# A change to a kernel

A Trainium2 kernel in Tile for eight cores. Each change is traced through the code before it is run; then its result is given, and at the end why.

## The inputs

From the reference program:

~~~python
kernel_name = 'mk_prb_d1_jaxref_r4_d07222'
~~~

The reference program's inputs, by name, type and shape, before any split over the cores:

~~~text
L0_attn_h_t: bfloat16 [8, 1024, 256]
L0_attn_W_DQ: bfloat16 [256, 32]
L0_attn_b_DQ: bfloat16 [32]
L0_attn_W_UQ: bfloat16 [32, 1024]
L0_attn_b_UQ: bfloat16 [1024]
L0_attn_W_DKV: bfloat16 [256, 32]
L0_attn_b_DKV: bfloat16 [32]
L0_attn_W_UK: bfloat16 [32, 1024]
L0_attn_b_UK: bfloat16 [1024]
L0_attn_W_UV: bfloat16 [32, 1024]
L0_attn_b_UV: bfloat16 [1024]
L0_attn_W_QR: bfloat16 [32, 256]
L0_attn_b_QR: bfloat16 [256]
L0_attn_W_KR: bfloat16 [256, 32]
L0_attn_b_KR: bfloat16 [32]
L0_attn_W_O: bfloat16 [1024, 256]
L0_attn_b_O: bfloat16 [256]
L0_ffn_g_info: bfloat16 [12, 2, 256]
L0_ffn_W_qkv: bfloat16 [256, 768]
L0_ffn_W_proj: bfloat16 [256, 256]
L0_ffn_b_proj: bfloat16 [256]
~~~

## The kernel

This version passes the check below. Parts that the changes do not touch are left out, as marked.

~~~python
import math
import concourse.bass as bass
import concourse.tile as tile
from concourse import mybir
from concourse.masks import make_identity
F32 = mybir.dt.float32
F16 = mybir.dt.float16
BF16 = mybir.dt.bfloat16
I32 = mybir.dt.int32
AF = mybir.ActivationFunctionType
ALU = mybir.AluOpType
AX = mybir.AxisListType
NT = 8
NH = 8
FH = 16
SCALE = 1.0 / math.sqrt(160.0)
EPS = 1e-5
EB = 20
SHIFT = 20.0
SLOT = 904.0
def input_shard_spec():
    return {"L0_attn_h_t": (("core_a", "core_b", "hbm"), None, None)}
def kernel(tc, ins, outs):
    nc = tc.nc
    I = lambda n: ins["L0_attn_" + n]
    J = lambda n: ins["L0_ffn_" + n]
    out = outs[0]
    import contextlib
    with contextlib.ExitStack() as st:
# ... lines 30 to 33 left out
        ps_m = st.enter_context(tc.psum_pool(name="ps_m", bufs=3))
        ps_a = st.enter_context(tc.psum_pool(name="ps_a", bufs=1))
        PE, ACT, DVE = mybir.EngineType.PE, mybir.EngineType.Activation, mybir.EngineType.DVE
        first = contextlib.ExitStack()
        first.enter_context(tc.manual_schedule(engines={PE, ACT}))
        def psm(shape, dt=F32):
            return ps_m.tile(shape, dt, tag="mx", name="mx")
        def psa(shape, dt=F32):
            return ps_a.tile(shape, dt, tag="acc", name="acc")
        x_sb = cp.tile([128, NT, 256], BF16, name="x_sb")
# ... lines 44 to 48 left out
        wqkv = cp.tile([128, 2, 768], BF16, name="wqkv")
        nc.sync.dma_start(out=wqkv[:], in_=J("W_qkv").rearrange("(k p) d -> p k d", p=128))
        eps_t = cp.tile([128, 1], F32, name="eps_t")
        nc.vector.memset(eps_t[:], EPS)
        warm = cp.tile([128, 1], F32, name="warm")
        nc.scalar.activation(out=warm[:], in_=eps_t[:], func=AF.Sqrt)
        wt0 = ep.tile([128, 2, 1024], BF16, tag="E", bufs=EB, name="wt0")
        wt1 = ep.tile([128, 2, 1024], BF16, tag="E", bufs=EB, name="wt1")
# ... lines 57 to 64 left out
        wcat = cp.tile([128, 2, 160], BF16, name="wcat")
        for i, n in enumerate(("W_DKV", "W_KR", "W_DKV", "W_KR", "W_DQ")):
            nc.sync.dma_start(out=wcat[:, :, 32 * i:32 * i + 32], in_=I(n).rearrange("(k p) d -> p k d", p=128))
        qg = cp.tile([128, 256], BF16, name="qg")
        nc.sync.dma_start(out=qg[:], in_=J("g_info")[0, 0:1, :].broadcast_to([128, 256]))
        bkv = cp.tile([128, 1], BF16, name="bkv")
        for i, n in enumerate(("b_DKV", "b_KR", "b_DKV", "b_KR")):
            nc.sync.dma_start(out=bkv[32 * i:32 * i + 32, :], in_=I(n).rearrange("(d o) -> d o", o=1))
        bdq = cp.tile([32, 1], BF16, name="bdq")
        nc.sync.dma_start(out=bdq[:], in_=I("b_DQ").rearrange("(d o) -> d o", o=1))
        bkvr = cp.tile([1, 32], BF16, name="bkvr")
        nc.sync.dma_start(out=bkvr[:], in_=I("b_DKV").rearrange("(o d) -> o d", o=1))
        wo = ep.tile([128, NH, 256], BF16, tag="E", bufs=EB, name="wo")
        nc.sync.dma_start(out=wo[:], in_=I("W_O").rearrange("(h p) d -> p h d", p=128))
        wpj = cp.tile([128, 2, 256], BF16, name="wpj")
        nc.sync.dma_start(out=wpj[:], in_=J("W_proj").rearrange("(k p) d -> p k d", p=128))
        brow = cp.tile([1, 2, 256], BF16, name="brow")
        nc.sync.dma_start(out=brow[:, 0, :], in_=I("b_O").rearrange("(o d) -> o d", o=1))
        nc.sync.dma_start(out=brow[:, 1, :], in_=J("b_proj").rearrange("(o d) -> o d", o=1))
        id16 = cp.tile([128, 128], F16, name="id16")
        make_identity(nc, id16[:])
        wqp = cp.tile([128, 2, 2, FH, 32], BF16, name="wqp")
        nc.gpsimd.memset(wqp[:].bitcast(F32), 0.0)
        idb = cp.tile([128, 128], BF16, name="idb")
        make_identity(nc, idb[:])
        id32 = cp.tile([128, 128], F32, name="id32")
        make_identity(nc, id32[:])
        ones = cp.tile([1, 128], F16, name="ones")
        nc.vector.memset(ones[:], 1.0)
        oneb = cp.tile([1, 128], BF16, name="oneb")
        nc.vector.memset(oneb[:], 1.0)
        mEO = cp.tile([128, 2], F32, name="mEO")
# ... lines 97 to 99 left out
        mv = cp.tile([128, NT, 2], F32, name="mv")
        std = cp.tile([128, NT], F32, name="std")
        rstd = cp.tile([128, NT], F32, name="rstd")
        nmr = cp.tile([128, NT], F32, name="nmr")
        xn = ep.tile([128, NT, 256], F16, tag="E", bufs=EB, name="xn")
        xnT = cp.tile([128, 2, 1024], F16, name="xnT")
        for n in range(NT):
            stt = wp.tile([128, 6], F32, tag="bn", bufs=4, name="bn")
            nc.vector.bn_stats(out=stt[:], in_=x_sb[:, n, :])
            nc.vector.bn_aggr(out=mv[:, n, :], in_=stt[:])
        c1 = cp.tile([128, 1], F32, name="c1")
# ... lines 111 to 113 left out
        cEO = cp.tile([128, 2], F32, name="cEO")
# ... lines 115 to 119 left out
        for n in (0, 1, 2, 3, 4, 5, 6, 7):
            eng = nc.vector if n in (0, 1, 2, 6) else nc.gpsimd
            eng.tensor_scalar(out=xn[:, n, :], in0=x_sb[:, n, :], scalar1=rstd[:, n:n + 1],
                              scalar2=nmr[:, n:n + 1], op0=ALU.mult, op1=ALU.add)
        def wq_pad(g, qk):
            nc.gpsimd.tensor_copy(
                out=wqp[:, qk, :, 4 * g:4 * g + 4, 0:16],
                in_=wqkv[:, :, qk * 256 + 64 * g:qk * 256 + 64 * g + 64].rearrange("p k (h d) -> p k h d", d=16))
        wq_pad(0, 1)
        wq_pad(0, 0)
        uqT = cp.tile([128, NH, 34], BF16, name="uqT")
        ukT = cp.tile([128, NH, 34], BF16, name="ukT")
        uvT = cp.tile([128, NH, 34], BF16, name="uvT")
        aw = cp.tile([33, NH, 64], F16, name="aw")
        nw = cp.tile([128, 2, 256], F16, name="nw")
        biasb = cp.tile([128, 256], F16, name="biasb")
        def f_wT(src, dst, r):
            p = psm([128, NH, 34], BF16)
            for h in range(NH):
                nc.tensor.transpose(out=p[:, h, 0:r], in_=src[0:r, h * 128:(h + 1) * 128], identity=idb[0:r, 0:r])
            nc.scalar.copy(out=dst[:, :, 0:r], in_=p[:, :, 0:r])
        def f_aw():
            p = psm([33, NH, 32])
            for h in range(NH):
                nc.tensor.matmul(out=p[:, h, :], lhsT=uqT[:, h, 0:33], rhs=ukT[:, h, 0:32], start=True, stop=True)
            nc.vector.tensor_scalar(out=aw[:, :, 0:32], in0=p[:], scalar1=SCALE, scalar2=None, op0=ALU.mult)
            nc.gpsimd.tensor_scalar(out=aw[:, :, 32:64], in0=wqr[0:33, 0:256].rearrange("p (h d) -> p h d", d=32),
                                    scalar1=SCALE, scalar2=0.0, op0=ALU.mult, op1=ALU.add)
        def f_nw(c):
            p = psm([128, 256])
            for j in range(4):
                h = 4 * c + j
                nc.tensor.matmul(out=p[32 * j:32 * j + 32, :], lhsT=uvT[:, h, 0:32], rhs=wo[:, h, :],
                                 start=True, stop=True)
            nc.vector.tensor_copy(out=nw[:, c, :], in_=p[:])
        def f_biasb():
            p = psm([128, 256])
            for h in range(NH):
                nc.tensor.matmul(out=p[:], lhsT=uvT[:, h, 32:33].broadcast_to([128, 128]), rhs=wo[:, h, :], start=(h == 0),
                                 stop=False)
            for i in range(2):
                nc.tensor.matmul(out=p[:], lhsT=oneb[:], rhs=brow[:, i, :], start=False, stop=(i == 1))
            nc.vector.tensor_copy(out=biasb[:], in_=p[:])
        def tr_quarter(u):
            pt = psm([128, 2, 256], F16)
            for j in range(2):
                for k in range(2):
                    nc.tensor.transpose(out=pt[:, k, j * 128:(j + 1) * 128],
                                        in_=xn[:, 2 * u + j, k * 128:(k + 1) * 128], identity=id16[:])
            nc.vector.tensor_copy(out=xnT[:, :, u * 256:(u + 1) * 256], in_=pt[:])
        qT = cp.tile([128, 4, 1024], F16, name="qT")
        kE = cp.tile([128, 4, 1024], F16, name="kE")
        kO = cp.tile([128, 4, 1024], F16, name="kO")
        def ffn_qk(g, qk, lo, w, act=False, dst=None, pool=psm, pm=False):
            sl = slice(lo, lo + w)
            q_, e_, o_ = dst or (qT[:, g, :], kE[:, g, :], kO[:, g, :])
            p = pool([128, 512])
            for k in range(2):
                nc.tensor.matmul(out=p[:, 0:w], lhsT=wqp[:, qk, k, 4 * g:4 * g + 4, :], rhs=xnT[:, k, sl],
                                 start=(k == 0), stop=(k == 1))
            if qk == 0:
                nc.vector.tensor_scalar(out=q_[:, sl], in0=p[:, 0:w], scalar1=c1[:], scalar2=None, op0=ALU.add)
            else:
                if pm:
                    kt = wp.tile([128, 256], F16, tag="kt", name="kt")
                    nc.vector.tensor_copy(out=kt[:], in_=p[:, 0:w])
                    for i, o in enumerate((e_, o_)):
                        nc.gpsimd.tensor_scalar(out=o[:, sl], in0=kt[:], scalar1=mEO[:, i:i + 1],
                                                scalar2=cEO[:, i:i + 1], op0=ALU.mult, op1=ALU.add)
                    return
                nc.vector.tensor_scalar(out=e_[:, sl], in0=p[:, 0:w], scalar1=mEO[:, 0:1], scalar2=cEO[:, 0:1],
                                        op0=ALU.mult, op1=ALU.add)
                if act:
                    nc.scalar.activation(out=o_[:, sl], in_=p[:, 0:w], func=AF.Identity, scale=mEO[:, 1:2],
                                         bias=cEO[:, 1:2])
                else:
                    nc.vector.tensor_scalar(out=o_[:, sl], in0=p[:, 0:w], scalar1=mEO[:, 1:2], scalar2=cEO[:, 1:2],
                                            op0=ALU.mult, op1=ALU.add)
        stage = {}
        def f_up(qk, u):
            if not stage:
                stage[0] = ep.tile([128, 2, 1024], F16, tag="E", bufs=EB, name="stage")
            p = psm([128, 256])
            for k in range(2):
                nc.tensor.matmul(out=p[:], lhsT=wqkv[:, k, qk * 256 + 128:qk * 256 + 256], rhs=xnT[:, k, u * 256:u * 256 + 256],
                                 start=(k == 0), stop=(k == 1))
            nc.vector.tensor_copy(out=stage[0][:, qk, u * 256:u * 256 + 256], in_=p[:])
        def f_fill(i):
            g = 2 + i % 2
            t, a = ((kE, cEO[:, 0:1]), (kO, cEO[:, 1:2]), (qT, c1[:]))[i // 2]
            nc.gpsimd.tensor_scalar(out=t[:, g, :], in0=wqp[:, 0].rearrange("p k h d -> p (k h d)"), scalar1=0.0, scalar2=a, op0=ALU.mult, op1=ALU.add)
        def f_sc(qk):
            for h in range(8):
                t = qT if qk == 0 else kO if h % 2 else kE
                j = 32 * (h % 4)
                nc.sync.dma_start(out=t[j:j + 16, 2 + h // 4, :], in_=stage[0][16 * h:16 * h + 16, qk, :])
        def quarter(u):
            tr_quarter(u)
            f_wT(wuq, uqT, 33)
            f_wT(wuk, ukT, 32)
            ffn_qk(0, 1, 256 * u, 256, act=(u == 0))
            ffn_qk(0, 0, 256 * u, 256)
            f_wT(wuv, uvT, 33)
        def ffn_block(chunks):
            return [("f", g, c, kp, eo) for g in range(4) for c in chunks for kp in range(4) for eo in range(2)]
        def mla_block(q0, nq):
            nk = 512 // nq
            return [("m", q0, nq, hp, k0, nk) for hp in range(4) for k0 in range(0, NT, nk)]
        seq = (ffn_block((0, 1)) + ffn_block((2,)) + mla_block(0, 256) + ffn_block((3,))[:16] + mla_block(256, 256) +
               ffn_block((3,))[16:] + mla_block(512, 256) + mla_block(768, 128) + mla_block(896, 128))
        E = {}
        S = {}
        def s_half(m):
            if m % 2 == 0:
                E[m // 2] = ep.tile([128, 2, 1024], BF16, tag="E", bufs=EB, name="E")
            et = E[m // 2]
            chain = seq[m][0] == "m" and seq[m][2] == 256 and seq[m][4] >= 4
            if not chain:
                S[m % 2] = ps_s.tile([128, 1024], F32, tag="s", name="s")
            sc = S[m % 2]
            if seq[m][0] == "f":
                _, g, c, kp, eo = seq[m]
                kk = kE if eo == 0 else kO
                v = sc[:].rearrange("p (j b q) -> p j b q", j=2, b=2)
                for b in range(2):
                    kb = 2 * kp + b
                    for j in range(2):
                        nc.tensor.matmul(out=v[:, j, b, :], lhsT=kk[64 * j:64 * j + 64, g, kb * 128:(kb + 1) * 128],
                                         rhs=qT[64 * j:64 * j + 64, g, c * 256:(c + 1) * 256], start=True, stop=True)
                nc.scalar.activation(out=et[:, m % 2, :], in_=sc[:], func=AF.Exp, scale=0.25)
            else:
                _, q0, nq, hp, k0, nk = seq[m]
                v = sc[:].rearrange("p (j b q) -> p j b q", j=2, b=nk)
                kk, ko = (kd, 512) if chain else (k2, 0)
                if not chain:
                    for j in range(2):
                        rs = slice(64 * j, 64 * j + 64)
                        nc.tensor.matmul(out=v[:, j, :, :], lhsT=oneK[rs, :],
                                         rhs=mq[rs, hp, None, q0 % 512:q0 % 512 + nq].broadcast_to([64, nk, nq]),
                                         start=True, stop=False, skip_group_check=True)
                for i in range(nk):
                    ks = slice((k0 + i) * 128 - ko, (k0 + i + 1) * 128 - ko)
                    for j in range(2):
                        rs = slice(64 * j, 64 * j + 64)
                        nc.tensor.matmul(out=v[:, j, i, :], lhsT=kk[rs, ks], rhs=q2[rs, hp, q0:q0 + nq],
                                         start=False, stop=True, skip_group_check=True)
                nc.scalar.activation(out=et[:, m % 2, :], in_=sc[:], func=AF.Exp)
        accs = {}
        zall = cp.tile([128, 16, 4, 2, 2], F32, name="zall")
        def av_ffn(m):
            _, g, c, kp, eo = seq[m]
            et = E[m // 2][:, eo, :].rearrange("p (j b q) -> p j b q", j=2, b=2)
            first = kp == 0 and eo == 0
            last = kp == 3 and eo == 1
            if first:
                accs["a"] = psa([128, 512])
            acc = accs["a"][:, 0:272].rearrange("p (h q s d) -> p h q s d", h=4, q=2, s=2)
            for b in range(2):
                kb = 2 * kp + b
                for j in range(2):
                    hd = 2 * j + eo
                    for qb in range(2):
                        nc.tensor.matmul(out=acc[:, hd, qb, :, :], lhsT=et[:, j, b, qb * 128:(qb + 1) * 128],
                                         rhs=va[:, kb, 4 * g + hd, :, :],
                                         start=(first and b == 0 and j == 0 and qb == 0),
                                         stop=(last and b == 1 and j == 1 and qb == 1), skip_group_check=True)
            if eo == 1:
                E.pop(m // 2)
            if last:
                return norm_ffn(g, c)
            return None
        def out_of_psum(w):
            f = wp.tile([128, 272], F32, tag="fa", bufs=3, name="fa")
            nc.vector.tensor_copy(out=f[:, 0:w], in_=accs["a"][:, 0:w])
            return f
        def norm_ffn(g, c):
            fs = out_of_psum(272)[:].rearrange("p (h q s d) -> p h q s d", h=4, q=2, s=2)
            z = zall[:, 4 * g + c, :, :, :]
            nc.gpsimd.tensor_copy(out=z, in_=fs[:, :, :, :, 16])
            zc = wp.tile([128, 4, 2, 2], F32, tag="zc", name="zc")
            nc.gpsimd.tensor_scalar(out=zc[:], in0=fs[:, :, :, :, 16], scalar1=1e-30, scalar2=0.0, op0=ALU.max, op1=ALU.add)
            def norm():
                zr = wp.tile([128, 4, 2, 2], F32, tag="zr", name="zr")
                nc.vector.reciprocal(out=zr[:], in_=zc[:])
                nc.gpsimd.tensor_tensor(out=zr[:], in0=zr[:],
                                        in1=selq[:, None, 2 * c:2 * c + 2, :].broadcast_to([128, 4, 2, 2]), op=ALU.mult)
                o1 = wp.tile([128, 4, 2, 2, 16], F32, tag="o1", name="o1")
                nc.gpsimd.tensor_tensor(out=o1[:], in0=fs[:, :, :, :, 0:16],
                                        in1=zr[:, :, :, :, None].broadcast_to([128, 4, 2, 2, 16]), op=ALU.mult)
                nc.gpsimd.tensor_tensor(
                    out=of[:, 2 * c:2 * c + 2, 64 * g:64 * g + 64].rearrange("p q (h d) -> p h q d", d=16),
                    in0=o1[:, :, :, 0, :], in1=o1[:, :, :, 1, :], op=ALU.add)
            return norm
        uns = {}
        def av_mla(m):
            _, q0, nq, hp, k0, nk = seq[m]
# ... lines 316 to 319 left out
            if hp == 0 and k0 == 0:
                uns[q0] = wp.tile([128, 2, 256], F16, tag="un", bufs=5, name="un")
# ... lines 322 to 331 left out
            if m % 2 == 1:
                E.pop(m // 2)
            if not last:
                return None
            hq = hp // 2
            eng = nc.gpsimd if m < 191 else nc.vector
            ft = out_of_psum(w)
            fs = ft[:, 0:w].rearrange("p (h q d) -> p h q d", h=4, q=nb)
            def norm():
                zr = wp.tile([128, 4, nb], F32, tag="zr2", name="zr2")
                nc.vector.reciprocal(out=zr[:], in_=fs[:, :, :, 32])
                eng.tensor_tensor(
                    out=uns[q0][:, 0:nb, 128 * hq:128 * hq + 128].rearrange("p q (h d) -> p h q d", d=32),
                    in0=fs[:, :, :, 0:32], in1=zr[:, :, :, None].broadcast_to([128, 4, nb, 32]), op=ALU.mult)
            return q0, nb, hq, norm
        def rsqrt(x, shape, tag, eng):
            y = cp.tile(shape, F32, name=tag + "y")
            t = cp.tile(shape, F32, name=tag + "t")
# ... lines 350 to 359 left out
        wg = cp.tile([128, 2, 48], F16, name="wg")
        ss = cp.tile([128, NT, FH], F32, name="ss")
        vraw = cp.tile([128, NT, 256], F16, name="vraw")
        bkvr16 = cp.tile([1, 48], F16, name="bkvr16")
        sims = cp.tile([128, 3, NT], F32, name="sims")
        vm = cp.tile([128, NT, 34], F16, name="vm")
        mall = cp.tile([128, 8, 2], F32, name="mall")
        selk = cp.tile([128, NT, 2], F32, name="selk")
        selq = cp.tile([128, NT, 2], F32, name="selq")
        unsel = cp.tile([128, NT, 2], F32, name="unsel")
        va = cp.tile([128, NT, FH, 2, 17], BF16, name="va")
        of = cp.tile([128, NT, 256], F16, name="of")
# ... lines 372 to 374 left out
        def f_wg0():
            qgf = wp.tile([128, 256], F32, tag="qgf", bufs=1, name="qgf")
            nc.gpsimd.tensor_tensor(out=qgf[:], in0=qg[:], in1=qg[:], op=ALU.mult)
            tmps.append(qgf)
            for k in range(2):
                tmp = wp.tile([128, 256], F32, tag="wgt", name="wgt")
                nc.gpsimd.tensor_tensor(out=tmp[:], in0=wqkv[:, k, 0:256], in1=qg[:], op=ALU.mult)
                tmps.append(tmp)
        def f_wg1():
            qss = wp.tile([128, FH], F32, tag="qss", bufs=1, name="qss")
            nc.vector.tensor_reduce(out=qss[:], in_=tmps[0][:].rearrange("p (h d) -> p h d", d=16), axis=AX.X, op=ALU.add)
            tmps.append(rsqrt(qss, [128, FH], "qg", nc.gpsimd))
            for k in range(2):
                nc.gpsimd.tensor_copy(out=wg[:, k, 16:48], in_=wcat[:, k, 0:32])
            nc.vector.memset(bkvr16[:], 0.0)
            nc.vector.tensor_copy(out=bkvr16[:, 16:48], in_=bkvr[:])
        def f_wg2():
            for k in range(2):
                tmr = wp.tile([128, FH], F32, tag="wgr", name="wgr")
                nc.vector.tensor_reduce(out=tmr[:], in_=tmps[1 + k][:].rearrange("p (h d) -> p h d", d=16), axis=AX.X, op=ALU.add)
                nc.vector.tensor_tensor(out=wg[:, k, 0:16], in0=tmr[:], in1=tmps[3][:], op=ALU.mult)
        def f_sim(n):
# ... lines 397 to 408 left out
            qv = wp.tile([128, 256], F16, tag="qv", bufs=3, name="qv")
            nc.vector.tensor_copy(out=qv[:], in_=p[:])
            sqs[n] = wp.tile([128, 256], F32, tag="sq", bufs=6, name="sq")
            nc.gpsimd.tensor_tensor(out=sqs[n][:], in0=qv[:], in1=qv[:], op=ALU.mult)
        def f_simr(n):
            nc.vector.tensor_reduce(out=ss[:, n, :], in_=sqs[n][:].rearrange("p (h d) -> p h d", d=16), axis=AX.X,
                                    op=ALU.add)
        def f_v(n):
            p = psm([128, 256])
            for k in range(2):
                nc.tensor.matmul(out=p[:], lhsT=xnT[:, k, n * 128:(n + 1) * 128], rhs=wqkv[:, k, 512:768],
                                 start=(k == 0), stop=(k == 1))
            nc.vector.tensor_copy(out=vraw[:, n, :], in_=p[:])
        rns = []
        def f_simq():
            rns.append(rsqrt(ss, [128, NT, FH], "rn", nc.gpsimd))
        def f_simx():
            pd = pdt[0]
            cs = cp.tile([128, NT, FH], F32, name="cs")
# ... lines 428 to 432 left out
            mm = cp.tile([128, 2], F32, name="mm")
# ... lines 434 to 439 left out
        mg = cp.tile([128, 2], F32, name="mg")
        m22 = cp.tile([2, 2], F32, name="m22")
        ones32 = cp.tile([2, 128], F32, name="ones32")
        mp = {}
        def f_mask0():
            nc.vector.tensor_reduce(out=mg[:], in_=mall[:].rearrange("p r f -> p f r"), axis=AX.X, op=ALU.max)
        def f_mask1():
            pt = psm([2, 128])
            nc.tensor.transpose(out=pt[:], in_=mg[:], identity=id32[:])
            m2 = cp.tile([2, 1], F32, name="m2")
            nc.vector.tensor_reduce(out=m2[:], in_=pt[:], axis=AX.X, op=ALU.max)
            nc.vector.tensor_scalar(out=m22[:], in0=id32[0:2, 0:2], scalar1=m2[:], scalar2=None, op0=ALU.mult)
        def f_mask2():
            pt = psm([128, 2])
            nc.tensor.matmul(out=pt[:], lhsT=ones32[:], rhs=m22[:], start=True, stop=True)
            ma = cp.tile([128, 2], F32, name="ma")
            nc.vector.tensor_copy(out=ma[:], in_=pt[:])
            thr = cp.tile([128, 1], F32, name="thr")
# ... lines 458 to 465 left out
            for n in range(NT):
                nc.gpsimd.tensor_copy(out=va[:, n, :, :, 16], in_=selk[:, n, None, :].broadcast_to([128, FH, 2]))
                for s in range(2):
                    eng = nc.vector if (s == 0 and (n < 2 or n % 2 == 0)) or (s == 1 and n < 1) else nc.gpsimd
                    eng.tensor_scalar(out=va[:, n, :, s, 0:16],
                                      in0=vraw[:, n, :].rearrange("p (h d) -> p h d", d=16),
                                      scalar1=selk[:, n, s:s + 1], scalar2=0.0, op0=ALU.mult, op1=ALU.add)
            nc.vector.tensor_scalar(out=unsel[:], in0=selq[:], scalar1=0.25, scalar2=None, op0=ALU.is_lt)
        k2 = cp.tile([128, 1024], F16, name="k2")
        kd = cp.tile([128, 512], F16, name="kd")
        oneK = cp.tile([128, 128], F16, name="oneK")
        mq = cp.tile([128, 4, 512], F16, name="mq")
        cq = cp.tile([33, 1024], F16, name="cq")
        q2 = cp.tile([128, 4, 1024], F16, name="q2")
        def f_memsets():
            nc.gpsimd.memset(ones32[:], 1.0)
            nc.gpsimd.memset(cq[32:33, :], 1.0)
            nc.gpsimd.memset(oneK[:].bitcast(F32), 0.0)
            for j in range(2):
                nc.gpsimd.memset(oneK[64 * j:64 * j + 1, :], 1.0)
            for i in range(4):
                nc.gpsimd.memset(mq[:, i, :].bitcast(F32), 0.0)
            nc.gpsimd.memset(vm[:, :, 32:34], 1.0)
        def f_k(u):
            sl = slice(u * 256, (u + 1) * 256)
            p = psm([128, 256])
            for k in range(2):
                nc.tensor.matmul(out=p[:], lhsT=wcat[:, k, 0:128], rhs=xnT[:, k, sl], start=(k == 0), stop=(k == 1))
            nc.vector.tensor_scalar(out=k2[:, sl], in0=p[:], scalar1=bkv[:], scalar2=None, op0=ALU.add)
            if u >= 2:
                so = slice((u - 2) * 256, (u - 1) * 256)
                nc.vector.scalar_tensor_tensor(out=kd[:, so], in0=p[:], scalar=bkv[:], in1=k2[:, so], op0=ALU.add,
                                               op1=ALU.subtract)
        def f_c(u):
            sl = slice(u * 256, (u + 1) * 256)
            p = psm([32, 256])
            for k in range(2):
                nc.tensor.matmul(out=p[:], lhsT=wcat[:, k, 128:160], rhs=xnT[:, k, sl], start=(k == 0), stop=(k == 1))
            nc.vector.tensor_scalar(out=cq[0:32, sl], in0=p[:], scalar1=bdq[:], scalar2=None, op0=ALU.add)
        def f_q(hp, c):
            sl = slice(c * 256, (c + 1) * 256)
            p = psm([128, 256])
            nc.tensor.matmul(out=p[:], lhsT=aw[:, 2 * hp:2 * hp + 2, :], rhs=cq[:, sl], start=True, stop=True)
            nc.vector.tensor_copy(out=q2[:, hp, sl], in_=p[:])
        nmT = cp.tile([NH, 512], F16, name="nmT")
        nmq = {}
        def f_max(qb, hp, t):
            if qb not in nmq:
                nmq[qb] = wp.tile([128, NH, 2], F32, tag="nm2", name="nm2")
            nm2 = nmq[qb]
            qs, ts = slice(qb * 128, qb * 128 + 128), slice(t * 512, (t + 1) * 512)
            ps = {}
            for j in range(2):
                ps[j] = psm([128, 512])
                rs = slice(64 * j, 64 * j + 64)
                nc.tensor.matmul(out=ps[j][:], lhsT=q2[rs, hp, qs], rhs=k2[rs, ts], start=True, stop=True)
            for j in range(2):
                nc.vector.tensor_reduce(out=nm2[:, 2 * hp + j, t:t + 1], in_=ps[j][:], axis=AX.X, op=ALU.max, negate=True)
        nms = {}
        def f_nm(qb):
            nms[qb] = wp.tile([128, NH], F16, tag="nm", name="nm")
            with nc.allow_low_precision(reason="softmax shift rounded to fp16"):
                nc.vector.tensor_reduce(out=nms[qb][:], in_=nmq[qb][:], axis=AX.X, op=ALU.min)
        def f_maxT(qb):
            pt = psm([NH, 128], F16)
            nc.tensor.transpose(out=pt[:], in_=nms[qb][:], identity=id16[:])
            nc.vector.tensor_copy(out=nmT[:, qb % 4 * 128:qb % 4 * 128 + 128], in_=pt[:])
        def f_maxD(c):
            dl = slice(c % 2 * 256, c % 2 * 256 + 256)
            for hp in range(4):
                for j in range(2):
                    nc.sync.dma_start(out=mq[64 * j:64 * j + 1, hp, dl], in_=nmT[2 * hp + j:2 * hp + j + 1, dl])
        flag = cp.tile([1, 1], I32, name="flag")
        gd = {}
        def f_guard1():
            g1 = ep.tile([128, 4, 256], F32, tag="E", bufs=EB, name="g1")
# ... lines 542 to 551 left out
            ok = cp.tile([128, 1], F32, name="ok")
            nc.vector.tensor_reduce(out=ok[:], in_=a, axis=AX.X, op=ALU.min)
            gd["ok"] = ok
        def f_guard2():
            pt = psm([1, 128])
            nc.tensor.transpose(out=pt[:], in_=gd["ok"][:], identity=id32[:])
            mn = cp.tile([1, 1], F32, name="mn")
            nc.vector.tensor_reduce(out=mn[:], in_=pt[:], axis=AX.X, op=ALU.min)
            nc.vector.tensor_scalar(out=flag[:], in0=mn[:], scalar1=0.5, scalar2=None, op0=ALU.is_lt)
        def f_guard3():
            bad = nc.values_load(flag[0:1, 0:1], engines=(mybir.EngineType.PE, mybir.EngineType.Activation,
                                                          mybir.EngineType.DVE))
            with tc.If(bad > 0, preferred_fallthrough_block=False):
                pA, pB = psm([128, 512]), psm([128, 512])
                mb = ep.tile([128, 2, 1024], BF16, tag="E", bufs=EB, name="mb")
                sm = ep.tile([128, 1024], F32, tag="E", bufs=EB, name="fsm")
                ee = ep.tile([128, 2, 1024], F16, tag="E", bufs=EB, name="fe")
                w = wp.tile([128, 128], F32, tag="fbw", bufs=1, name="fbw")
                sc = wp.tile([128, 4], F32, tag="fsc", bufs=1, name="fsc")
                o0 = wp.tile([128, 16], F32, tag="fo0", bufs=1, name="fo0")
# ... lines 572 to 577 left out
                for g in range(4):
                    for j in range(4):
                        rs = slice(64 * (j // 2), 64 * (j // 2) + 64)
                        kk = kO if j % 2 else kE
                        h = 4 * g + j
                        for n in range(NT):
                            for s in range(2):
# ... lines 585 to 604 left out
                                if s == 0:
                                    nc.vector.tensor_scalar(out=o0[:], in0=pB[:, 0:16], scalar1=sc[:, 3:4], scalar2=None,
                                                            op0=ALU.mult)
                                else:
                                    nc.vector.scalar_tensor_tensor(out=of[:, n, 16 * h:16 * h + 16], in0=pB[:, 0:16],
                                                                   scalar=sc[:, 3:4], in1=o0[:], op0=ALU.mult, op1=ALU.add)
        parts = {}
        ots = {}
        uts = {}
        def f_ofT(n):
            pt = psm([128, 2, 128], F16)
            for k in range(2):
                nc.tensor.transpose(out=pt[:, k, :], in_=of[:, n, k * 128:(k + 1) * 128], identity=id16[:])
            ots[n] = wp.tile([128, 2, 128], F16, tag="ot", bufs=3, name="ot")
            nc.vector.tensor_copy(out=ots[n][:], in_=pt[:])
        def f_unT(q0, qb, k):
            pt = psm([128, 128], F16)
            nc.tensor.transpose(out=pt[:], in_=uns[q0][:, qb, k * 128:(k + 1) * 128], identity=id16[:])
            uts[q0 // 128 + qb, k] = wp.tile([128, 128], F16, tag="ut", bufs=6, name="ut")
            nc.vector.tensor_copy(out=uts[q0 // 128 + qb, k][:], in_=pt[:])
        def mm_ffn(p, n):
            for k in range(2):
                nc.tensor.matmul(out=p[:], lhsT=ots[n][:, k, :], rhs=wpj[:, k, :], start=(k == 0),
                                 stop=(k == 1))
        def mm_mla(p, n):
            for k in range(2):
                nc.tensor.matmul(out=p[:], lhsT=uts[n, k][:], rhs=nw[:, k, :], start=(k == 0),
                                 stop=(k == 1))
        def f_xb(i):
            parts[i] = ep.tile([128, 4, 256], F32, tag="E", bufs=EB, name="part")
            nc.gpsimd.tensor_tensor(out=parts[i][:], in0=x_sb[:, 4 * i:4 * i + 4, :],
                                    in1=biasb[:, None, :].broadcast_to([128, 4, 256]), op=ALU.add)
        def f_part(n):
            p = psm([128, 256])
            (mm_mla if n < 4 else mm_ffn)(p, n)
            nc.vector.tensor_tensor(out=parts[n // 4][:, n % 4, :], in0=p[:], in1=parts[n // 4][:, n % 4, :], op=ALU.add)
        def f_out(n):
            p = psm([128, 256])
            (mm_ffn if n < 4 else mm_mla)(p, n)
            res = wp.tile([128, 256], BF16, tag="res", bufs=3, name="res")
            nc.vector.tensor_tensor(out=res[:], in0=p[:], in1=parts[n // 4][:, n % 4, :], op=ALU.add)
            rv = ep.tile([128, 8, 256], BF16, tag="E", bufs=EB, name="rv")
            with tc.collective(replica_groups=[list(range(8))], shared_outs=[rv[:]], sems=1) as cc:
                (recv,) = cc.sems
                cc.remote_dma_broadcast_einops(rv[:], res[:], remote_sem=recv, repeat="R p f -> S p R f")
                cc.wait_inc(recv, 16, acquire=[rv[:]])
            nc.sync.dma_start(out=out.rearrange("r (p n) d -> p r n d", n=NT)[:, :, n, :], in_=rv[:])
        class Job:
            def __init__(self, slot, dl, pe, banks, dve, f, mode=128, tol=120, key=None, after=(), gap=1, pool=0):
                self.slot, self.dl, self.pe, self.banks, self.dve, self.f, self.mode, self.tol = (
                    slot, dl, pe, banks, dve, f, mode, tol)
                self.key, self.after, self.gap, self.pool = key, after, gap, pool
            def ready(self, m):
                return (self.slot <= m and all(k in done and done[k] + self.gap <= m for k in self.after)
                        and all(avail.get(k, 0) < M["pe"] + 300 for k in self.after))
        jobs = []
        done = {}
        avail = {}
        def add(*a, **k):
            jobs.append(Job(*a, **k))
        M = dict(pe=0.0, dve=0.0, mode=64, exp=[-904.0, -904.0], bank=[0.0] * 3, acc=0.0, pool=3000.0, av=0, patience=0)
        def switch(mode):
            if M["mode"] != mode:
                M["pe"] += 109
                M["mode"] = mode
        def dve_ops(t, costs):
            for c in costs:
                M["dve"] = max(M["dve"], t + 190) + c
            return M["dve"]
        def fits(j, limit):
            t = M["pe"]
            if j.banks:
                t = max(t, sorted(M["bank"])[j.banks - 1] + 140)
                if t - M["pe"] > M["patience"]:
                    return False
            sw = 0 if M["mode"] == j.mode or not j.pe else 109 * (2 if j.mode == 128 else 1)
            return t + sw + j.pe <= limit + j.tol
        def run(j):
            if j.pe:
                switch(j.mode)
            if j.banks:
                M["pe"] = max(M["pe"], sorted(M["bank"])[j.banks - 1] + 140)
            M["pe"] += j.pe
            j.f()
            done[j.key] = M["m"]
            end = dve_ops(M["pe"], j.dve)
            if j.pool:
                M["pool"] = max(M["pool"], end) + j.pool
                avail[j.key] = M["pool"] + 150
            if j.banks:
                bk = sorted(M["bank"])
                for i in range(j.banks):
                    bk[i] = end if j.banks == 1 else end - 600 * (j.banks - 1 - i)
                M["bank"] = bk
        QM, LAG, BATCH = 64, 6, 2
        first_slot = {0: 96, 1: 128, 2: 160, 3: 176}
        for u in range(1, 4):
            add(2 * u - 2, 2 * u, 260, 1, [330], lambda u=u: tr_quarter(u))
            add(2 * u - 2, 2 * u, 280, 1, [330, 330], lambda u=u: ffn_qk(0, 1, 256 * u, 256))
        add(2, 7, 280, 1, [330], lambda: ffn_qk(0, 0, 256, 256))
        for n in range(NT):
            add(4, 20, 380, 1, [330], lambda n=n: f_sim(n), tol=250, key=("sim", n), after=["wg"], pool=625)
            add(5 + n, 99, 0, 0, [335], lambda n=n: f_simr(n), key=("simr", n), after=[("sim", n)], gap=1)
        add(0, 99, 0, 0, [160, 160], f_simq, key="simq", after=[("simr", n) for n in range(NT)], gap=0, pool=3500)
        add(0, 99, 0, 0, [200, 200, 70, 70, 70, 100, 330], f_simx, key="simx", after=["simq"], gap=1)
        add(4, 99, 0, 0, [], lambda: [wq_pad(1, qk) for qk in (1, 0)])
        add(0, 2, 0, 0, [335, 130, 130, 60, 60], f_wg1, key="wg1", pool=1900)
        add(2, 9, 0, 0, [335, 335, 80, 80], f_wg2, key="wg", after=["wg1"])
        for i in range(6):
            add(13 + i, 0, 0, 0, [], lambda i=i: f_fill(i), key=("fill", i), after=["wg1"], pool=1085)
        add(12, 99, 0, 0, [], f_memsets)
        for u in range(4):
            add(9 + u, 16 + 2 * u - 1, 280, 1, [330, 330], lambda u=u: ffn_qk(1, 1, 256 * u, 256))
        add(8, 15, 280, 1, [330], lambda: ffn_qk(1, 0, 0, 256))
        add(12, 23, 280, 1, [330], lambda: ffn_qk(1, 0, 256, 256))
        for qk in (1, 0):
            for u in range(4):
                add(8, 27, 280, 1, [330], lambda qk=qk, u=u: f_up(qk, u), key=("up", qk, u))
            add(8, 29, 0, 0, [], lambda qk=qk: f_sc(qk), key=("sc", qk), after=[("up", qk, u) for u in range(4)] + [("fill", i) for i in range(6)])
        for n in range(NT):
            add(10 + n, 22 + n, 280, 1, [330], lambda n=n: f_v(n), tol=200, key=("v", n))
        MK = 16
        add(MK, 99, 0, 0, [85], f_mask0, key="m0", after=["simx"], gap=5)
        add(MK + 1, 32, 60, 1, [200, 130], f_mask1, key="m1", after=["m0"])
        add(MK + 2, 34, 60, 1, [70, 130, 200, 80, 80, 18, 18, 196, 196, 196, 196, 196, 80], f_mask2, key="m2", after=["m1"] + [("v", n) for n in range(NT)], pool=5000)
        add(20, 34, 150, 1, [330], f_aw, key="aw")
        add(46, 90, 300, 1, [330], lambda: f_nw(0), tol=200, key="nw0")
        add(47, 90, 300, 1, [330], lambda: f_nw(1), tol=200, key="nw1")
        add(48, 94, 1310, 1, [330], f_biasb, tol=700, key="biasb")
        for u in range(4):
            add(16 + u, 40, 280, 1, [330, 330], lambda u=u: f_k(u), key=("k", u))
        for u in range(4):
            add((18, 40, 62, 80)[u], (40, 60, 82, 100)[u], 280, 1, [330], lambda u=u: f_c(u), key=("c", u))
        fq0 = {0: 22, 1: 50, 2: 72, 3: 90}
        for c in range(4):
            for hp in range(4):
                add(fq0[c] + hp, fq0[c] + 20, 150, 1, [330], lambda hp=hp, c=c: f_q(hp, c), key=("q", hp, c),
                    mode=QM, after=["aw", ("c", c)])
        for g in range(2):
            add(46 + 3 * g, 62 + 8 * g, 280, 1, [330], lambda g=g: ffn_qk(g, 0, 512, 256))
            add(80 + g, (111, 119)[g], 280, 1, [330], lambda g=g: ffn_qk(g, 0, 768, 256))
        add(99, 0, 0, 0, [], lambda: f_xb(0), key="xb0", after=["biasb"])
        add(140, 0, 0, 0, [], lambda: f_xb(1), key="xb1")
        maxes = [(qb, hp, t) for qb in range(NT) for hp in range(4) for t in range(2)]
        def first_av(a):
            return seq[a][3] == 0 and seq[a][4] == 0 if seq[a][0] == "f" else seq[a][3] % 2 == 0 and seq[a][4] == 0
        def s_cost(m):
            return 262 if m > 191 or seq[m][0] == "f" or seq[m][2] == 256 and seq[m][4] >= 4 else 524
        def run_av(m):
            a = M["av"]
            M["av"] += 1
            switch(128)
            if seq[a][0] == "f":
                _, g, c, kp, eo = seq[a]
                if first_av(a):
                    M["pe"] = max(M["pe"], M["acc"] + 140)
                M["pe"] += 205
                last = av_ffn(a)
                if last:
                    M["acc"] = dve_ops(M["pe"], [348])
                    M["pool"] = max(M["pool"], M["acc"]) + 350
                    avail["fs", a], done["fs", a] = M["pool"] + 150, m
                    add(m + 1, 0, 0, 0, [169], last, key=("rec", a), after=[("fs", a)], pool=1250)
                    if g == 3 and c == 3:
                        add(m + 2, 0, 0, 0, [270] * 4 + [200] * 3 + [335], f_guard1, key="g1", after=[("rec", a)])
                        add(m + 5, 0, 60, 1, [198, 69], f_guard2, key="g2", after=["g1"], gap=3)
                        add(m + 7, 0, 0, 0, [], f_guard3, key="g3", after=["g2"], gap=2)
                        for n in range(NT):
                            add(m + 8 + n, 0, 90, 1, [198], lambda n=n: f_ofT(n), key=("oT", n), after=["g3"])
                            add(m + 9 + n, 0, 270, 1, [335],
                                (lambda n=n: f_out(n)) if n < 4 else (lambda n=n: f_part(n)),
                                key=("end" if n < 4 else "part", n),
                                after=[("oT", n), "xb1"] + ([("part", n)] if n < 4 else []))
                return last
            if first_av(a):
                M["pe"] = max(M["pe"], M["acc"] + 140)
            M["pe"] += 205
            fin = av_mla(a)
            if fin:
                M["acc"] = dve_ops(M["pe"], [348])
                avail["fs", a], done["fs", a] = M["acc"] + 150, m
                q0, nb, hq, norm = fin
                add(m + 1, 0, 0, 0, [110] if a < 191 else [110, 335], norm, key=("rec", a), after=[("fs", a)],
                    pool=625 * (a < 191))
                for qb in range(nb):
                    n = q0 // 128 + qb
                    add(m + 1, 0, 50, 1, [140], lambda q0=q0, qb=qb, hq=hq: f_unT(q0, qb, hq), key=("uT", n, hq), after=[("rec", a)])
                    if hq == 1:
                        add(m + 2, 0, 270, 1, [335],
                            (lambda n=n: f_part(n)) if n < 4 else (lambda n=n: f_out(n)),
                            key=("part" if n < 4 else "end", n),
                            after=[("uT", n, 0), ("uT", n, 1), "xb0"]
                            + ([] if n < 4 else [("part", n)]))
            return fin is not None
        def filler():
            if M["av"] < 192 and not first_av(M["av"]) and "a" in accs and M["mode"] == 128:
                nc.tensor.matmul(out=accs["a"][:, 272:400], lhsT=kE[:, 0, 0:128], rhs=qT[:, 0, 0:128], start=False, stop=False,
                                 skip_group_check=True)
                M["pe"] += 66
        quarter(0)
        f_wg0()
        first.close()
        st.enter_context(tc.manual_schedule(engines={PE, ACT, DVE}))
        for m in range(192):
            M["m"] = m
            while "m2" in done and m - M["av"] > 2 * (EB - 2 - ("biasb" not in done) - (m >= 96) - (m >= 136) - 3 * (m > 160)):
                run_av(m)
            while True:
                late = [j for j in jobs if j.dl and j.dl <= m]
                if not late:
                    break
                j = next((j for j in late if all(k in done and avail.get(k, 0) < M["pe"] + 300 for k in j.after)), None)
                if j is None:
                    break
                jobs.remove(j)
                run(j)
            switch(64)
            M["pe"] = max(M["pe"], M["exp"][-2] + 140) + s_cost(m)
            if seq[m][0] == "m":
                assert ("mD", seq[m][1] // 256) in done
                assert all(("q", hp, seq[m][1] // 256) in done for hp in range(4))
            s_half(m)
            M["exp"].append(max(M["exp"][-1], M["pe"] + 190) + SLOT)
            ncost = s_cost(m + 1)
            limit = max(M["exp"][-1] - 190, M["exp"][-2] + 140 + ncost) - ncost
            eff = 0
            def try_job(js, tol):
                for j in js:
                    if j.pe == 0 or fits(j, limit + tol):
                        jobs.remove(j)
                        run(j)
                        return 600 if j.pe else 1
                return 0
            def av_time():
                a = M["av"]
                if avail.get("m2", 1e9) > M["pe"] or a > m - 2 or a > 191:
                    return None
                return max(M["pe"], M["acc"] + 140) if first_av(a) else M["pe"]
            def try_av():
                t = av_time()
                if t is None or t - M["pe"] > M["patience"]:
                    return 0
                if t + 205 + (109 if M["mode"] == 128 else 218) > limit + 40:
                    return 0
                run_av(m)
                return 1
            def try_max(ahead):
                if not maxes or m < 24:
                    return 0
                qb, hp, t = maxes[0]
                c = qb // 2
                if ("q", hp, c) not in done or ("k", 3) not in done:
                    return 0
                left = len(maxes) - 16 * (3 - c)
                forced = m + left + 7 >= first_slot[c]
                behind = 64 - len(maxes) < aim(m)
                if not forced and not (behind or ahead and M["dve"] < limit):
                    return 0
                if forced and took[0] >= 1:
                    return 0
                job = Job(0, 0, 270, 2, [598, 598], lambda: f_max(qb, hp, t), mode=64)
                if not forced and (M["dve"] > limit + 1200 or not fits(job, limit + (100 if behind else 0))):
                    return 0
                took[0] += 1
                maxes.pop(0)
                run(job)
                if hp == 3 and t == 1:
                    add(m + 1, first_slot[c] - 5, 0, 0, [85], lambda qb=qb: f_nm(qb), key=("nm", qb))
                    add(m + 2, first_slot[c] - 4, 60, 1, [67], lambda qb=qb: f_maxT(qb), key=("mT", qb),
                        after=[("nm", qb)])
                    if qb % 2 == 1:
                        add({2: 113, 3: 145}.get(c, 0), first_slot[c] - 3, 0, 0, [], lambda c=c: f_maxD(c),
                            key=("mD", c), after=[("mT", qb - 1), ("mT", qb)])
                return 512
            def aim(m):
                pts = ((0, 0), (34, 0), (158, 64), (999, 64))
                for (a, u), (e, v) in zip(pts, pts[1:]):
                    if a <= m < e:
                        return u + (v - u) * (m - a) / (e - a)
            took = [0]
            def ready_jobs():
                r = [j for j in jobs if j.ready(m)]
                r.sort(key=lambda j: (not (j.key and j.key[0] in ("sim", "simr")), j.dl or 0, j.slot))
                return r
            while try_job([j for j in ready_jobs() if j.pe == 0], 0):
                pass
            M["patience"] = 60
            free = limit - M["pe"]
            r = ready_jobs()
            hot = [j for j in r if j.key in ("m1", "m2") or j.dl and j.dl <= m + 2 or m - j.slot > 14]
            navs = m - 1 - M["av"] if av_time() is not None else 0
            if (M["mode"] == 128 or hot or navs >= BATCH or not navs) and (free >= 218 + 410 or hot or not navs):
                while True:
                    r = ready_jobs()
                    hot = [j for j in r if j.pe == 0 or j.key in ("m1", "m2") or j.dl and j.dl <= m + 2 or m - j.slot > 14]
                    x = try_job(hot, 150)
                    if not x and m - M["av"] > LAG:
                        x = try_av()
                    x = x or try_job(r, 0) or try_av()
                    if not x and M["mode"] == 128:
                        M["patience"] = 400
                        x = try_av() or try_job(ready_jobs(), 0)
                    if not x:
                        break
                    eff += x
            M["patience"] = 60
            while True:
                x = try_max(False) or try_max(True)
                if not x:
                    M["patience"] = 2000
                    x = try_max(False)
                if not x:
                    break
                eff += x
            while try_job([j for j in ready_jobs() if j.pe == 0], 0):
                pass
            if eff < 500 and "a" in accs:
                filler()
        M["m"] = 1000
        while M["av"] < 192 or jobs:
            if M["av"] < 192:
                run_av(192)
            while True:
                M["m"] += 10
                j = next((j for j in jobs if j.ready(M["m"])), None)
                if j is None:
                    M["pe"] += 100 * (M["av"] == 192)
                    break
                jobs.remove(j)
                run(j)
        print("MODEL", *[round(x) for x in M["exp"][2:]])
~~~

## The check

Each version is built for the chip and then run in the instruction-level simulator with its race detector on. The run must end, and the outputs must be finite and agree with the reference within bounds. A version can fail by a data race, a semaphore race, a deadlock, NaN or inf, wrong values, a read of memory that it has not written, or a refusal by the build. The simulator fills memory that was never written with NaN and refuses most reads of bytes that still belong to an earlier tile. Tile gives a tile its slot at its first write; tiles of one tag take their slots in the order in which the code first writes them, while other ready work may be reordered; a deadlock over slots is found when the kernel is built.

## Change 1, to the kernel above

~~~diff
--- before.py
+++ after.py
@@ -226,7 +226,7 @@
             nk = 512 // nq
             return [("m", q0, nq, hp, k0, nk) for hp in range(4) for k0 in range(0, NT, nk)]
         seq = (ffn_block((0, 1)) + ffn_block((2,)) + mla_block(0, 256) + ffn_block((3,))[:16] + mla_block(256, 256) +
-               ffn_block((3,))[16:] + mla_block(512, 256) + mla_block(768, 128) + mla_block(896, 128))
+               ffn_block((3,))[16:] + mla_block(512, 256) + mla_block(768, 256))
         E = {}
         S = {}
         def s_half(m):
@@ -696,7 +696,7 @@
                 for i in range(j.banks):
                     bk[i] = end if j.banks == 1 else end - 600 * (j.banks - 1 - i)
                 M["bank"] = bk
-        QM, LAG, BATCH = 64, 6, 2
+        QM, LAG, BATCH, LATE, OVER = 64, 6, 4, 20, 40
         first_slot = {0: 96, 1: 128, 2: 160, 3: 176}
         for u in range(1, 4):
             add(2 * u - 2, 2 * u, 260, 1, [330], lambda u=u: tr_quarter(u))
@@ -768,9 +768,10 @@
                     if g == 3 and c == 3:
                         add(m + 2, 0, 0, 0, [270] * 4 + [200] * 3 + [335], f_guard1, key="g1", after=[("rec", a)])
                         add(m + 5, 0, 60, 1, [198, 69], f_guard2, key="g2", after=["g1"], gap=3)
-                        add(m + 7, 0, 0, 0, [], f_guard3, key="g3", after=["g2"], gap=2)
+                        add(m + 7, 0, 0, 0, [], f_guard3, key="g3", after=["g2", ("mD", 3)], gap=3)
                         for n in range(NT):
-                            add(m + 8 + n, 0, 90, 1, [198], lambda n=n: f_ofT(n), key=("oT", n), after=["g3"])
+                            add(m + 8 + n, 0, 90, 1, [198], lambda n=n: f_ofT(n), key=("oT", n),
+                                after=["g3"] + ([("end" if n < 6 else "part", n - 2)] if n > 1 else []))
                             add(m + 9 + n, 0, 270, 1, [335],
                                 (lambda n=n: f_out(n)) if n < 4 else (lambda n=n: f_part(n)),
                                 key=("end" if n < 4 else "part", n),
@@ -844,7 +845,7 @@
                 t = av_time()
                 if t is None or t - M["pe"] > M["patience"]:
                     return 0
-                if t + 205 + (109 if M["mode"] == 128 else 218) > limit + 40:
+                if t + 205 + (109 if M["mode"] == 128 else 218) > limit + OVER:
                     return 0
                 run_av(m)
                 return 1
@@ -893,7 +894,7 @@
             r = ready_jobs()
             hot = [j for j in r if j.key in ("m1", "m2") or j.dl and j.dl <= m + 2 or m - j.slot > 14]
             navs = m - 1 - M["av"] if av_time() is not None else 0
-            if (M["mode"] == 128 or hot or navs >= BATCH or not navs) and (free >= 218 + 410 or hot or not navs):
+            if (M["mode"] == 128 or hot or navs >= BATCH or not navs) and (free >= 218 + 410 or m - M["av"] > LATE and free >= 218 + 160 or hot or not navs):
                 while True:
                     r = ready_jobs()
                     hot = [j for j in r if j.pe == 0 or j.key in ("m1", "m2") or j.dl and j.dl <= m + 2 or m - j.slot > 14]
~~~

### Trace

1. Hunks in order.
 - `seq`: the tail `mla_block(768, 128) + mla_block(896, 128)` becomes `mla_block(768, 256)`. It touches slots 176..191, S tiles, `mq`, `q2`, `kd`, `acc`, `uns`, tag "ut".
 - `BATCH` 2 to 4; new constants `LATE = 20`, `OVER = 40`.
 - `f_guard3` also waits for `("mD", 3)`, with gap 3.
 - `oT` n waits for `("end", n-2)` or `("part", n-2)` when n > 1. It touches tag "ot" (bufs 3) and `of`.
 - `try_av`: `limit + 40` becomes `limit + OVER`.
 - The batch gate gains `m - M["av"] > LATE and free >= 218 + 160`.

2. Length of `seq`. `ffn_block((0, 1))` is 4·2·4·2 = 64, `ffn_block((2,))` 32, three 256-wide MLA blocks 16 each, the two halves of `ffn_block((3,))` 16 each, giving 64+32+16+16+16+16+16 = 176. Before, two blocks of 4·2 = 8 followed. Now one block of 4·4 = 16 follows. The total remains 192, so `range(192)`, `M["av"] < 192` and `m < 191` still match. `s_cost(192)` leaves through `m > 191` before it indexes `seq`.

3. Does the new tail chain onto the right score tile? Slots 176, 177, 178, 179 have k0 = 0, 2, 4, 6. At 178, `chain` is true and no tile is made; `S[0]` is the tile of 176. At 179, `S[1]` is that of 177. The last trip, 190 and 191 (hp 3), pairs with 188 and 189. The chained operand is `kd`, sliced from `k0*128 - 512`: k0 = 4 gives 0..256, k0 = 6 gives 256..512, inside [128, 512]. `kd[:, so]` is the high half minus `k2` of the low half, so base plus difference gives the wanted score. `f_k(2)` and `f_k(3)` write it with deadline 40.

4. Accumulation bits of that chain. `v[:, j, :, :]` has 2·256 = 512 fp32 columns, one bank for each j. `oneK` with `start=True` covers the bank; every later matmul has `start=False`. The Trainium skill's PSUM page says that ScalarE does not change the bits and that a matmul without the first flag adds where the bit is set; the Exp reading `sc` in between therefore leaves the sum. No other start=True can hit that bank while the S tile lives: `acc` and `mx` are other tiles. The next S tile with the same parity is made only after the chained user. Closed.

5. Shift operand: for q0 = 768 `mq[rs, hp, None, 256:512]` is read. `f_maxD(3)` writes `dl` 256..512 from `nmT` 256..512, filled by `f_maxT(6)` and `f_maxT(7)`. The assert needs `("mD", 3)` before 176; the old block started at 176 too. WAR against `mla_block(256)` (slots 128..143): mD 3 has slot 145. Closed.

6. Can the changed batching miss an assert? Before "m2", `av_time()` is None, so `navs` is 0 and `not navs` opens the gate as before; emission up to m2 is the same. Afterwards the q jobs have deadlines (110 at most) and mD is forced: `m + left + 7 >= first_slot[c]` lets one max through each slot regardless of fit, so for c = 3 the 16th is issued by about slot 168. nm, mT, mD have deadlines 171, 172, 173, and the `late` loop asks for done predecessors and their `avail`, which is no delay here since these predecessors have no pool time. Closed for 176.

7. AV consumption for the new block. `first_av` is hp even and k0 = 0: 176 and 184. Two groups of 8 AVs. The `last` expression is in omitted lines of av_mla; the same function handles the other three 256-wide blocks, with nb = 2 in `fs`, but its text cannot be checked here. `uns` has bufs 5 and is now made for 0, 256, 512, 768: four tiles, no slot is reused. At a = 191 `eng` is `nc.vector` and `fs` is SBUF, legal.

8. Tag "ut", bufs 6: does the wider block need eight slots? Tiles for n = 4, 5 (four) are held until `f_out(4)` and `f_out(5)`, which need `("part", n)`, hence oT and g3. `uT(6,0)` and `uT(7,0)` after a = 183 make six. `uT(6,1)` would be the seventh, written by DVE in manual order; if `f_out(4)` came later on PE, that could be a cycle, once PE is stopped ahead of it (for example with no `mx` tile free). `uT(6,1)` needs rec 191. AV 191 can only run in the tail, since `a > m - 2` refuses it and the forced distance at m = 191 is 26. In the tail the inner loop runs every ready job before the next `run_av(192)`, with `M["m"]` rising by 10, so slots and gaps hold. The chain g1, g2, g3, oT, end, part has no pool time, hence no `avail` delay beyond rec 159 and rec 175. AV 159 is forced by m = 186; AV 175 precedes 191 by 16 AVs, 16·205 = 3280 ns of model time, against a pool cost of 625 for each MLA rec. The end 4 and 5 jobs also stand earlier in the list. The seventh tile therefore comes after the release. Closed with a margin that depends on the modelled Pool clock.

9. Is the new job graph cyclic? oT2 after end0; end0 after oT0, xb1, part0; part0 after its uTs and xb0. oT5 after end3, oT6 after part4, oT7 after part5; part4 after oT4 and xb1. n = 5 gives `("end", 3)`, n = 6 gives `("part", 4)`; every key is one that some job sets. g3 after g2 and mD 3; mD 3 depends on maxes only. No cycle, and the tail loop ends. For "ot" (bufs 3): oT n follows the reader of oT n-2, so at most two tiles are unread; safer than before.

10. The If block, later than before, may stand between a chain's two halves. It uses its own `mx` and E tiles, and its values are loaded on PE, ACT and DVE. Lines 572 to 577 and 585 to 604 are left out. `of` is written in it and read by `f_ofT` only after "g3". Closed as far as printed.

11. E slots, 20. The forced loop after 160 holds m - av to 2·(20-2-1-1-3) = 26, so at most 14 E tiles live, plus two parts: 16. The If adds three: 19. `rv` comes after g3 and is released by its store, which needs no later PE work of this core. The batch gate only runs AVs earlier or leaves them to this unchanged bound. Closed.

12. Tag "fa", bufs 3. A fourth evacuation before the first rec would block DVE. Groups are 8 AVs; one slot takes a few AVs, plus up to seven forced at slot 161. That is at most two group ends before recs, which run as pe-0 jobs in the next slots once Pool time allows. In the tail the groups are now 8 apart instead of 4, which relaxes it. Closed on the model.

13. `OVER` equals the old 40. `LATE` only widens a permission; the order of first writes remains the emitted order, and Tile adds the waits.

14. Weighing: no failure was found. The riskiest access is the chained accumulation at 178..191 and the "ut" seventh tile; the first is closed by `S[m % 2]` parity with `kd`, the second by AV 191 being run only in the tail after the ready jobs. Remaining doubt lies in omitted av_mla lines and Pool timing. Forecast: passes.

Verdict before the run: it passes the check (chance of passing: 83 in 100).

### Result

The version passed the check.

## Why change 1 passed

A near version deadlocked:

~~~text
concourse.bass_interp.DeadlockException: Deadlock detected!
Tile ot_11144 (needed by I-11145, InstTensorCopy from kernel.py::619) is waiting for a slot of tag 'ot' (without tag= or offset=, a tile's tag is its name) of pool 'work' (bufs=3); all of that tag's slots are held by ot_11103, ot_11108, ot_11139.
Tile mx_11221 (needed by I-11222, InstMatmult from kernel.py::622) is waiting for a slot of tag 'mx' (without tag= or offset=, a tile's tag is its name) of pool 'ps_m' (bufs=3); all of that tag's slots are held by mx_11141, mx_11184, mx_11217.
If the tiles on a line above must be live at the same time, raise bufs= for their tag or give some of them another tag.
[cut]
~~~

From that version to this one:

~~~diff
--- before.py
+++ after.py
@@ -771,5 +771,6 @@
                         add(m + 7, 0, 0, 0, [], f_guard3, key="g3", after=["g2", ("mD", 3)], gap=3)
                         for n in range(NT):
-                            add(m + 8 + n, 0, 90, 1, [198], lambda n=n: f_ofT(n), key=("oT", n), after=["g3"])
+                            add(m + 8 + n, 0, 90, 1, [198], lambda n=n: f_ofT(n), key=("oT", n),
+                                after=["g3"] + ([("end" if n < 6 else "part", n - 2)] if n > 1 else []))
                             add(m + 9 + n, 0, 270, 1, [335],
                                 (lambda n=n: f_out(n)) if n < 4 else (lambda n=n: f_part(n)),
~~~

The weakest place is the stretch after "g3", where several `f_ofT` jobs can be emitted before the readers of the earlier tiles. Each takes a slot of tag "ot" (`bufs=3`), and a slot is free only after `mm_ffn` in `f_out(n)` or `f_part(n)` has read that tile on PE. The key that keeps it right is `after=["g3"] + ([("end" if n < 6 else "part", n - 2)] if n > 1 else [])`. `f_ofT(n)` is emitted only after the reader of `ots[n - 2]`, so when a tile is made at most two tiles, itself included, lack an emitted reader.

The near version had only `after=["g3"]`. Its message shows the result: the `ot` tile needed by an InstTensorCopy waits while three `ot` tiles hold every slot, and a `mx` tile needed by an InstMatmult waits while three `mx` tiles hold all three banks. The cycle is this: PE and DVE run in manual order. DVE stops at the copy in `f_ofT` (line 619), so the `mx` tiles do not drain. PE therefore stops at the transpose in `f_unT` (line 622), which stands ahead of the `mm_ffn` reads that would free an `ot` tile. The rule, that a tag's slots are refused until a holder is released, comes from the message and `bufs=3`.

The longer block reuses the parity rule of `S[m % 2]` and `kd`, as the earlier 256-wide blocks do.

On a chip. No chip run of this version is shown, and a pass in the simulator leaves that open.

The trace in hindsight. The forecast was right. Step 9 decided it: it found the new `after` keys acyclic and tag "ot" bounded at two unread tiles, the place where the near version locked.

Step 11's count of 14 holds: a distance of 26 before `s_half(m)` leaves 27 halves after it, which touch at most 14 tiles. The step leaves out `g1`, also of tag "E", which is emitted before the If; even counted as still live beside the If's three tiles it makes 20, which fits `EB = 20`.

Steps 8 and 12 rested on the modelled Pool clock, step 7 on left-out av_mla lines, step 10 on left-out If lines. The pass settles "ut", "fa" and E slots for this build.

To carry over. When a scheduler change lets several producer jobs of one rotating tag become ready together on manually ordered engines, count the tiles emitted before their readers against `bufs`; where the count can exceed it, an `after` key that ties a producer to an earlier reader is one cure.
